# Two-layer graph network: sorted edge messages, batch and layer normalization

A Trainium2 kernel in raw Bass, and a series of changes to it. Each change is traced through the code, then its result is given.

The kernel runs two message-passing layers over N nodes of D features, in edge tiles of 512. Edges are put in key order by a counting sort: the tensor engine counts one-hot products, the vector engine forms prefix sums and places, and gpsimd scatters payload rows into sorted0 or, where dst is out of order, sorted1. For each layer the sync engine loads sorted edge rows, gpsimd gathers node rows and scatters one row per key, and the tensor, scalar and vector engines compute the messages. Between the layers, node tiles rotate through four slots of node_x and node_d for normalization and are stored to x1_tab and out. Each engine's block runs a series of software-pipelined loops, and counted semaphores order the engines and DMAs against each other.

## The inputs

The reference program's inputs, by name, type and shape:

~~~text
x: float32 [50000, 256]
src: int32 [25000]
dst: int32 [25000]
edge_attr_20: float32 [25000, 20]
L0_gnn_Wf1: float32 [20, 256]
L0_gnn_bf1: float32 [256]
L0_gnn_Wf2: float32 [256, 256]
L0_gnn_bf2: float32 [256]
L0_gnn_Wu1: float32 [256, 256]
L0_gnn_bu1: float32 [256]
L0_gnn_Wu2: float32 [256, 256]
L0_gnn_bu2: float32 [256]
L0_gnn_gamma: float32 [256]
L0_gnn_beta: float32 [256]
L1_gnn_theta_w: float32 [256, 256]
L1_gnn_theta_b: float32 [256]
L1_gnn_phi_w: float32 [256, 256]
L1_gnn_phi_b: float32 [256]
~~~

## The kernel

This version passes the check below. Parts that the changes do not touch are left out, as marked.

~~~python
from contextlib import ExitStack
import concourse.bass as bass
from concourse import mybir
F32 = mybir.dt.float32
BF16 = mybir.dt.bfloat16
I32 = mybir.dt.int32
U32 = mybir.dt.uint32
ALU = mybir.AluOpType
ACT = mybir.ActivationFunctionType
P = 128
SUB = 4
TE = SUB * P
LO = 256
ROUND = 1.5 * 2.0 ** 31
SKIP = 65536.0
EPS = 1e-5
class Tile:
    def __init__(self, c, unroll=1, k=None):
        self.c, self.unroll, self.k = c, unroll, k
        self.n = c if k is None else k * unroll + c
    def slot(self, m):
        return self.c % m
    def turn(self, m):
        return self.c // m if self.k is None else self.k * (self.unroll // m) + self.c // m
def pipeline(eng, count, unroll, stages):
    lags = max(lag for lag, _ in stages)
    def step(c, k=None):
        for lag, body in stages:
            if k is not None or 0 <= c - lag < count:
                body(Tile(c - lag, unroll, k))
    first = lags + max(unroll, 2)
    rounds = (count - first) // unroll
    for c in range(first):
        step(c)
    with eng.Fori(0, rounds) as k:
        for j in range(unroll):
            step(first + j, k)
    for c in range(first + rounds * unroll, count + lags):
        step(c)
def wait(eng, sem, value, most=None):
    if isinstance(value, int):
        if most is not None:
            value = min(value, most)
        if value <= 0:
            return
    eng.wait_ge(sem, value)
def build(nc, x, src, dst, attr, wf1, bf1, wf2, bf2, wu1, bu1, wu2, bu2, gamma, beta,
          theta_w, theta_b, phi_w, phi_b, out):
    N, D = x.shape
    E, G = attr.shape
    KC = D // P
    NT = -(-E // TE)
    COLS = NT * SUB
    EP = NT * TE
    PAD_KEY = N + 47
# ... lines 56 to 60 left out
    R = 5
    SLOTS = 4
    NN = N // (P * R)
    TAIL = N - NN * P * R
    ZR = 2 * R
    NZ = N // (P * ZR)
    assert TAIL <= P and N - NZ * P * ZR == TAIL
    ctx = ExitStack()
    with ctx:
        def sb(name, shape, dt=F32):
            return ctx.enter_context(nc.sbuf_tensor(name, shape, dt))
        def ps(name, shape, dt=F32):
            return ctx.enter_context(nc.psum_tensor(name, shape, dt))
        def sem(name):
            return ctx.enter_context(nc.semaphore(name))
        sorted0 = nc.dram_tensor("sorted0", (EP + 1, W0), F32).ap()
        sorted1 = nc.dram_tensor("sorted1", (EP + 1, W1), F32).ap()
        d_tab = nc.dram_tensor("d_tab", (N, D), F32).ap()
        x1_tab = nc.dram_tensor("x1_tab", (N, D), F32).ap()
# ... lines 80 to 161 left out
        pay0 = node_x_all[:, 0:COLS * W0].rearrange("p (t w) -> p t w", w=W0)
        gathered2 = node_d_all[:, 0:4 * SUB * D].rearrange("p (s g d) -> p s g d", s=4, g=SUB)
        stats = sb("stats", [P, SLOTS, R, 6])
        moment = sb("moment", [P, SLOTS, 5, R])
        spread = sb("spread", [P, SLOTS, 2, R])
        sd = sb("sd", [P, SLOTS, 2, R])
        inv = sb("inv", [P, SLOTS, 2, R])
        neg = sb("neg", [P, SLOTS, 2, R])
        bank = [ps(f"bank{i}", [P, TE]) for i in range(8)]
        s_pad = sem("padding_set")
# ... lines 172 to 175 left out
        s_w_in = sem("weights_loaded")
        s_zero = sem("zeros_made")
        s_fill = sem("d_tab_filled")
        s_prep = sem("vector_setup_step")
        s_w2 = sem("phi_minus_theta")
        s_wt = sem("weights_transposed")
        s_wt_used = sem("weights_copied")
        s_z0 = sem("z0_ready")
        s_h0 = sem("h0_in_psum")
        s_h0_v = sem("h0_step")
        s_pay0 = sem("payload0_laid_out")
        s_pay1 = sem("payload1_laid_out")
        def sort_sems(a):
            return {k: sem(f"{k}{a}") for k in (
                "split", "parts_c", "hot_c", "counted", "prefix", "offset", "base_in", "parts_s", "hot_s",
                "high_bank", "high_ready", "ready", "tab_hi_ready", "tab_ready", "added", "looked_up",
                "place_found", "place_ready", "pay_ready")} | {
                    "scattered": [sem(f"scattered{a}_{i}") for i in range(2)]}
        sort_s = [sort_sems(0), sort_sems(1)]
        def layer_sems(a, names):
            return {k: sem(f"{k}{a}") for k in names} | {
                "edges_in": [sem(f"edges_in{a}_{i}") for i in range(4)],
                "gathered": [sem(f"gathered{a}_{i}") for i in range(2)],
                "scattered": [sem(f"rows_scattered{a}_{i}") for i in range(2)]}
        l0 = layer_sems(0, ("key_bank", "key_row", "attr_bank", "attr_t", "h1_bank", "h1", "xt_bank", "xt",
                            "filt_bank", "msg", "same", "agg", "z_bank", "z", "h_bank", "d", "sq", "stats",
                            "tails", "tail_step", "ends"))
        l1 = layer_sems(1, ("key_bank", "key_row", "xt_bank", "xt", "xt2_bank", "xt2", "e_bank", "e", "same",
                            "best", "best_bank", "sum", "stats", "mv", "spread", "sd", "inv", "neg", "rows",
                            "tails", "tail_step", "ends"))
        s_sum = sem("column_sums")
        s_bn = sem("batch_norm_step")
        s_bn_sd = sem("batch_norm_sd")
        s_bn_v = sem("batch_norm_variance")
        nd = {k: sem(f"node_{k}") for k in ("step", "stats", "mv", "spread", "sd", "inv", "neg", "rows")}
        nd_in = [sem(f"node_in_{i}") for i in range(SLOTS)]
        nd_out = [sem(f"node_out_{i}") for i in range(SLOTS)]
# ... lines 213 to 218 left out
        next_rows = [t[1:EP + 1, :].rearrange("(t s p) w -> t p s w", s=SUB, p=P) for t in (sorted0, sorted1)]
        def node_tiles(t):
            return t[0:NN * P * R, :].rearrange("(t p r) d -> t p r d", p=P, r=R)
        WT = [W0, W1]
        KEY = [KEY0, KEY1]
        OTHER = [OTHER0, OTHER1]
        FULL = E // COLS
        REST = E - FULL * COLS
        def halves(a):
            return part_i[:, a, :].rearrange("p (t s) -> p t s", s=SUB)
        block = ctx.enter_context(nc.Block())
        @block.sync
        def _(sp):
            sp.wait_ge(s_pad, 1)
            for tile, slot, arr in ((key_i, 0, src), (key_i, 1, dst), (other_i, 0, dst), (other_i, 1, src)):
                sp.dma_start(tile[0:FULL, slot, :],
                             arr[0:FULL * COLS].rearrange("(p t) -> p t", t=COLS)).then_inc(s_key_in, 16)
                sp.dma_start(tile[FULL:FULL + 1, slot, 0:REST],
                             arr[FULL * COLS:E].rearrange("(p t) -> p t", p=1)).then_inc(s_key_in, 16)
            sp.dma_start(next_dst[0:FULL, :],
                         dst[1:FULL * COLS + 1].rearrange("(p t) -> p t", t=COLS)).then_inc(s_key_in, 16)
            sp.dma_start(next_dst[FULL:FULL + 1, 0:REST - 1],
                         dst[FULL * COLS + 1:E].rearrange("(p t) -> p t", p=1)).then_inc(s_key_in, 16)
            sp.dma_start(attr_s[0:FULL, :, :],
                         attr[0:FULL * COLS, :].rearrange("(p t) g -> p t g", t=COLS)).then_inc(s_attr_in, 16)
            sp.dma_start(attr_s[FULL:FULL + 1, 0:REST, :],
                         attr[FULL * COLS:E, :].rearrange("(p t) g -> p t g", p=1)).then_inc(s_attr_in, 16)
            sp.dma_start(wf1_s[:, :], wf1).then_inc(s_w_in, 16)
            for tile, w in ((wf2_s, wf2), (wu1_s, wu1), (wu2_s, wu2), (theta_n, theta_w), (phi_n, phi_w)):
                sp.dma_start(tile[:, :, :], w.rearrange("(c p) d -> p c d", p=P)).then_inc(s_w_in, 16)
            for j, b in enumerate((bf1, bf2, bu1, theta_b, phi_b)):
                sp.dma_start(cols[:, j, :], b.rearrange("(c p) -> p c", p=P),
                             allow_slow_non_contiguous=True).then_inc(s_w_in, 16)
            for j, b in enumerate((bu2, gamma, beta)):
                sp.dma_start(rows_b[:, j, :],
                             b.rearrange("(a d) -> a d", a=1).to_broadcast([P, D])).then_inc(s_w_in, 16)
            sp.wait_ge(s_const, 8)
            sp.dma_start(sorted0[EP:EP + 1, :], pad_row[:, :]).then_inc(s_pad_row, 16)
            sp.dma_start(sorted1[EP:EP + 1, :], pad_row[:, 0:W1]).then_inc(s_pad_row, 16)
            sp.wait_ge(s_pay1, 1)
            sp.wait_ge(s_order, 3)
            sp.dma_start(sorted1[0:EP, :].rearrange("(p t) w -> p (t w)", p=P),
                         pay1[:, :, :].rearrange("p t w -> p (t w)")).then_inc(s_in_order, 16)
            sp.wait_ge(s_zero, 1)
            zero_tiles = d_tab[0:NZ * P * ZR, :].rearrange("(t p r) d -> t p (r d)", p=P, r=ZR)
            with sp.Fori(0, NZ) as t:
                sp.dma_start(zero_tiles[t], node_d_all[:, 0:ZR * D]).then_inc(s_fill, 16)
            sp.dma_start(d_tab[NZ * P * ZR:N, :], node_d_all[0:TAIL, 0:D]).then_inc(s_fill, 16)
            def load_edges(a, ly):
                def body(t):
                    s = t.slot(4)
                    wait(sp, ly["key_bank"], t.n - 3)
                    wait(sp, ly["tails"], t.n - 3)
                    if a == 0:
                        wait(sp, ly["attr_bank"], t.n - 3)
                    wait(sp, ly["ends"], t.n - 3)
                    if t.k is None and t.c == 0:
                        for i in range(2 * (a == 0)):
                            sp.wait_ge(sort_s[a]["scattered"][i], 16 * SUB * ((NT + 1 - i) // 2))
                        sp.wait_ge(s_pad_row, 32)
                    sp.dma_start(edge[:, s, :, 0:WT[a]], sorted_rows[a][t.n]).then_inc(ly["edges_in"][s], 16)
                    sp.dma_start(next_key[:, s, :], next_rows[a][t.n][:, :, KEY[a]],
                                 allow_slow_non_contiguous=True).then_inc(ly["edges_in"][s], 16)
                return body
            pipeline(sp, NT, 4, [(0, load_edges(0, l0))])
            def load_nodes(t):
                s = t.slot(SLOTS)
                wait(sp, nd_out[s], t.turn(SLOTS) * 32)
                sp.dma_start(node_x[:, s, :, :], node_tiles(x)[t.n]).then_inc(nd_in[s], 16)
                sp.dma_start(node_d[:, s, :, :], node_tiles(d_tab)[t.n]).then_inc(nd_in[s], 16)
            sp.wait_ge(s_fill, 16 * (NZ + 1))
            for i in range(2):
                sp.wait_ge(l0["scattered"][i], 16 * SUB * ((NT + 1 - i) // 2))
            pipeline(sp, NN, SLOTS, [(0, load_nodes)])
            s = NN % SLOTS
            sp.wait_ge(nd_out[s], (NN // SLOTS) * 32)
            sp.dma_start(node_x[0:TAIL, s, 0, :], x[NN * P * R:N, :]).then_inc(nd_in[s], 16)
            sp.dma_start(node_d[0:TAIL, s, 0, :], d_tab[NN * P * R:N, :]).then_inc(nd_in[s], 16)
            sp.wait_ge(s_placed1, 1)
            pipeline(sp, NT, 4, [(0, load_edges(1, l1))])
        @block.gpsimd
        def _(pool):
            pool.memset(ones[:, :], 1.0).then_inc(s_const, 1)
            pool.memset(ident[:, :], 0.0).then_inc(s_const, 1)
            pool.memset(before[:, :], 1.0).then_inc(s_const, 1)
            pool.memset(pad_row[:, :], SKIP).then_inc(s_const, 1)
            pool.iota(iota_f[:, :], pattern=[[1, LO]], base=0, channel_multiplier=0,
                      allow_small_or_imprecise_dtypes=True).then_inc(s_const, 1)
# ... lines 307 to 313 left out
            def scatter_payload(a, so, table):
                def body(t):
                    s = t.slot(2)
                    pool.wait_ge(so["pay_ready"], t.n + 1)
                    pool.wait_ge(so["place_ready"], t.n + 1)
                    pool.nop(nofuse=True)
                    for g in range(SUB):
                        pool.indirect_dma_start(
                            out=table, out_offset=bass.IndirectOffsetOnAxis(
                                ap=place_i[:, s, g:g + 1].bitcast(U32), axis=0),
                            in_=pay_t[:, s, g, 0:WT[a]], in_offset=None).then_inc(so["scattered"][s], 16)
                return body
# ... lines 326 to 331 left out
                def body(t):
                    s = t.slot(2)
                    pool.wait_ge(ready[0], ready[1] * (t.n + 1))
                    pool.nop(nofuse=True)
                    for g in range(SUB):
                        pool.indirect_dma_start(
                            out=table, out_offset=bass.IndirectOffsetOnAxis(
                                ap=tail_i[:, t.slot(4), g:g + 1].bitcast(U32), axis=0),
                            in_=rows[:, s, g, :], in_offset=None, bounds_check=N - 1,
                            oob_is_err=False).then_inc(sems[s], 16)
                return body
            pipeline(pool, NT, 2, [(0, scatter_payload(0, sort_s[0], sorted0))])
            def gather0(t):
                s = t.slot(2)
                wait(pool, l0["xt_bank"], 2 * (t.n - 1))
                pool.wait_ge(l0["ends"], t.n + 1)
                pool.nop(nofuse=True)
                gather([ends_i[:, t.slot(4), 0, g:g + 1].bitcast(U32) for g in range(SUB)], x,
                       gathered[:, s], l0["gathered"][s])
            pool.wait_ge(s_fill, 16 * (NZ + 1))
            pipeline(pool, NT, 4, [(0, gather0), (3, scatter_tails(d_tab, (l0["d"], 2), d_rows, l0["scattered"]))])
            pool.wait_ge(s_in_order, 16)
            with pool.If(pool.value_load(out_of_order_i[0:1, 0:1]) > 0):
                pipeline(pool, NT, 2, [(0, scatter_payload(1, sort_s[1], sorted1))])
                for i in range(2):
                    pool.wait_ge(sort_s[1]["scattered"][i], 16 * SUB * ((NT + 1 - i) // 2))
            pool.sem_inc(s_placed1, 1)
            def gather1(t):
# ... lines 360 to 369 left out
            for s in range(SLOTS):
                pool.wait_ge(nd_out[s], 32 * ((NN + 1 + SLOTS - 1 - s) // SLOTS))
            pipeline(pool, NT, 4, [(0, gather1), (3, scatter_tails(out, (l1["rows"], 1), sq, l1["scattered"]))])
            for i in range(2):
# ... lines 374 to 378 left out
        def _(pe):
            def sort(a, so):
                pe.matmul(tab_bank[:, :], zeros_b[:, 0:P], zeros_b[:, :], start=True, stop=False, skip_group_check=True)
                def add_counts(s, last_sem):
                    for g in range(SUB):
                        for c in range(2):
                            mm = pe.matmul(tab_bank[:, c * LO:(c + 1) * LO], hot_hi[:, s, g, c * P:(c + 1) * P],
                                           hot_lo[:, s, g, :], start=False, stop=(g == SUB - 1 and c == 1),
                                           skip_group_check=True)
                    mm.then_inc(last_sem, 1)
                def count(t):
                    pe.wait_ge(so["hot_c"], t.n + 1)
                    add_counts(t.slot(2), so["counted"])
                pipeline(pe, NT, 2, [(0, count)])
                pe.wait_ge(so["prefix"], 4)
                pe.matmul(off_bank[:, 0:2], before[:, :], tot[:, :], start=True, stop=False, skip_group_check=True)
                pe.matmul(off_bank[:, 1:2], ones[:, 0:P], tot[:, 0:1], start=False, stop=True,
                          skip_group_check=True).then_inc(so["offset"], 1)
                pe.wait_ge(so["prefix"], 7)
                pe.matmul(tab_bank[:, 0:LO], ident[:, :], base[:, 0, :], start=True, stop=False, skip_group_check=True)
                pe.matmul(tab_bank[:, LO:2 * LO], ident[:, :], base[:, 1, :], start=False, stop=False,
                          skip_group_check=True).then_inc(so["base_in"], 1)
                def high_rows(t):
                    wait(pe, so["high_ready"], t.n - 1)
                    for g in range(SUB):
                        mm = pe.transpose(high_bank[t.slot(2)][:, g * P:(g + 1) * P],
                                          high_b[:, bass.ds(t.n * SUB + g, 1)].to_broadcast([P, P]), ident_b[:, :])
                    mm.then_inc(so["high_bank"], 1)
                def look_up(t):
                    s = t.slot(2)
                    pe.wait_ge(so["tab_ready"], t.n + 1)
                    pe.wait_ge(so["hot_s"], t.n + 1)
                    add_counts(s, so["added"])
                    pe.wait_ge(so["ready"], t.n + 1)
                    wait(pe, so["place_found"], t.n - 1)
                    for g in range(SUB):
                        to = bank[4 + 2 * s + g // 2][:, (g % 2) * LO:(g % 2 + 1) * LO]
                        for c in range(2):
                            hot = hot_hi_t[:, s, c, g * P:(g + 1) * P]
                            pe.matmul(to, hot, tab_hi[:, s, c * LO:(c + 1) * LO], start=(c == 0), stop=False)
                            pe.matmul(to, hot, tab_lo[:, s, c * LO:(c + 1) * LO], start=False, stop=False)
                        for e in range(g + 1):
                            mm = pe.matmul(to, earlier[:, s, e, g * P:(g + 1) * P], hot_lo[:, s, e, :],
                                           start=False, stop=(e == g))
                    mm.then_inc(so["looked_up"], 1)
                pipeline(pe, NT, 2, [(0, high_rows), (1, look_up)])
            pe.wait_ge(s_const, 8)
            pe.wait_ge(s_const_v, 4)
            pe.wait_ge(s_order, 2)
            pe.matmul(bank[7][:, 0:1], ones[:, 0:P], out_of_order[:, 0:1], start=True, stop=True).then_inc(s_order_pe, 1)
            pe.wait_ge(s_w_in, 16 * 14)
# ... lines 430 to 441 left out
            pe.wait_ge(s_h0_v, 2)
            pe.wait_ge(s_order, 3)
            sort(0, sort_s[0])
            pe.wait_ge(sort_s[0]["place_found"], NT)
            L = l0
            def keys_attrs(t):
                wait(pe, L["msg"], 2 * (t.n - 1))
                wait(pe, L["key_row"], t.n)
                pe.wait_ge(L["edges_in"][t.slot(4)], 32 * t.turn(4) + 32)
                for g in range(SUB):
                    mm = pe.transpose(bank[4][:, g * P:(g + 1) * P],
# ... lines 453 to 495 left out
            def filter_out(t):
                s = t.slot(2)
                pe.wait_ge(L["gathered"][s], 64 * t.turn(2) + 64)
                for c in range(KC):
                    if c == 0:
# ... lines 501 to 517 left out
            pipeline(pe, NT, 4, [(0, keys_attrs), (2, update_in), (3, update_out), (0, filter_in), (1, filter_out)])
            pe.wait_ge(L["stats"], NT)
            for j, acc in enumerate((acc_d, acc_q)):
                for g in range(SUB):
# ... lines 522 to 525 left out
            with pe.If(pe.value_load(out_of_order_i[0:1, 0:1]) > 0):
                sort(1, sort_s[1])
                pe.wait_ge(sort_s[1]["place_found"], NT)
            M = l1
            def edge_rows(t):
                s = t.slot(2)
                pe.wait_ge(M["gathered"][s], 128 * t.turn(2) + 128)
                for c in range(KC):
                    wait(pe, M["xt"], 2 * (t.n - 1) + c + 1)
# ... lines 535 to 562 left out
            def best_rows(t):
                s = t.slot(2)
                pe.wait_ge(M["best"], 2 * (t.n + 1))
                for j in range(2):
# ... lines 567 to 573 left out
                    mm.then_inc(M["best_bank"], 1)
            pipeline(pe, NT, 4, [(2, best_rows), (0, edge_rows), (1, edge_mlp)])
        @block.scalar
        def _(act):
            act.wait_ge(s_w_in, 16 * 14)
            act.wait_ge(s_const, 8)
            for c in range(KC):
                mm = act.activation(z0_wide[:, c, :], before[:, :], ACT.Silu, scale=0.0, bias=cols[:, 2, c:c + 1])
            mm.then_inc(s_z0, 1)
            act.wait_ge(s_wt, 1)
            for j, w in enumerate((w_dst, w_src)):
                for c in range(KC):
                    act.copy(w[:, c, :], bank[1 + 2 * j + c][:, 0:D]).then_inc(s_wt_used, 1)
            act.wait_ge(s_attr_in, 32)
            act.copy(pay0[:, :, 0:G], attr_s[:, :, :]).then_inc(s_pay0, 1)
            def sort(a, so, pay):
                def high_copy(t):
                    s = t.slot(2)
                    act.wait_ge(so["high_bank"], t.n + 1)
                    wait(act, so["ready"], t.n - 1)
                    act.copy(high_row[:, s, :], high_bank[s]).then_inc(so["high_ready"], 1)
                def lay_out(t):
                    s = t.slot(2)
                    wait(act, so["scattered"][s], 64 * t.turn(2))
                    act.copy(pay_t[:, s, :, 0:WT[a]],
                             pay[:, bass.ds(t.n * SUB, SUB), :]).then_inc(so["pay_ready"], 1)
                pipeline(act, NT, 2, [(0, high_copy), (1, lay_out)])
            act.wait_ge(s_pay0, 2)
            act.wait_ge(s_pay1, 1)
            act.wait_ge(s_order, 3)
            sort(0, sort_s[0], pay0)
            L = l0
            def keys_attrs(t):
                s = t.slot(2)
                wait(act, L["same"], t.n - 1)
                if not (t.k is None and t.c == 0):
                    act.wait_ge(L["key_row"], t.n)
                    act.copy(key_row[:, s, 0:1], key_row[:, 1 - s, TE:TE + 1])
                act.wait_ge(L["key_bank"], t.n + 1)
                act.copy(key_row[:, s, 1:TE + 1], bank[4][:, :]).then_inc(L["key_row"], 1)
                act.wait_ge(L["attr_bank"], t.n + 1)
                act.copy(attr_t[:, :], bank[5][0:G, :]).then_inc(L["attr_t"], 1)
            def silu_z(t):
                s = t.slot(2)
# ... lines 618 to 621 left out
            def squares(t):
                s = t.slot(2)
                wait(act, L["stats"], t.n - 1)
                for g in range(SUB):
                    if g % 2 == 0:
# ... lines 627 to 636 left out
            def copy_xt(t):
                s = t.slot(2)
                wait(act, L["msg"], 2 * (t.n - 1))
                for c in range(KC):
                    act.wait_ge(L["xt_bank"], 2 * t.n + c + 1)
                    act.copy(xt[:, s, c, :], bank[1 + c][:, :]).then_inc(L["xt"], 1)
            pipeline(act, NT, 4, [(0, keys_attrs), (2, silu_z), (3, squares), (0, silu_h1), (1, copy_xt)])
            act.wait_ge(s_bn_v, 1)
            act.activation(bn_tmp[:, :], bn_tmp[:, :], ACT.Sqrt).then_inc(s_bn_sd, 1)
            def roots(t, rows=P, r=R):
                s = t.slot(SLOTS)
                act.wait_ge(nd["spread"], t.n + 1)
                act.activation(sd[0:rows, s, :, 0:r], spread[0:rows, s, :, 0:r], ACT.Sqrt).then_inc(nd["sd"], 1)
            def norm_rows(t, rows=P, r=R):
                s = t.slot(SLOTS)
                act.wait_ge(nd["neg"], t.n + 1)
                for j in range(r):
                    act.activation(node_x[0:rows, s, j, :], node_d[0:rows, s, j, :], ACT.Identity,
                                   scale=inv[0:rows, s, 1, j:j + 1], bias=neg[0:rows, s, 1, j:j + 1])
                for j in range(r):
                    mm = act.activation(node_d[0:rows, s, j, :], node_d[0:rows, s, j, :], ACT.Identity,
                                        scale=inv[0:rows, s, 0, j:j + 1], bias=neg[0:rows, s, 0, j:j + 1])
                mm.then_inc(nd["rows"], 1)
            def store_nodes(t):
                s = t.slot(SLOTS)
                act.wait_ge(nd["rows"], t.n + 1)
                act.dma_start(node_tiles(x1_tab)[t.n], node_d[:, s, :, :]).then_inc(nd_out[s], 16)
                act.dma_start(node_tiles(out)[t.n], node_x[:, s, :, :]).then_inc(nd_out[s], 16)
            pipeline(act, NN, SLOTS, [(0, roots), (1, norm_rows), (2, store_nodes)])
            roots(Tile(NN), TAIL, 1)
            norm_rows(Tile(NN), TAIL, 1)
            s = NN % SLOTS
            act.wait_ge(nd["rows"], NN + 1)
            act.dma_start(x1_tab[NN * P * R:N, :], node_d[0:TAIL, s, 0, :]).then_inc(nd_out[s], 16)
            act.dma_start(out[NN * P * R:N, :], node_x[0:TAIL, s, 0, :]).then_inc(nd_out[s], 16)
            with act.If(act.value_load(out_of_order_i[0:1, 0:1]) > 0):
                sort(1, sort_s[1], pay1)
            M = l1
            def best_norm(t):
                s = t.slot(2)
                act.wait_ge(M["spread"], t.n + 1)
                act.activation(sd[:, s, 0, 0:SUB], spread[:, s, 0, 0:SUB], ACT.Sqrt).then_inc(M["sd"], 1)
                act.wait_ge(M["neg"], t.n + 1)
                wait(act, M["scattered"][s], 64 * t.turn(2))
                for g in range(SUB):
                    mm = act.activation(sq[:, s, g, :], d_rows[:, s, g, :], ACT.Identity,
                                        scale=inv[:, s, 0, g:g + 1], bias=neg[:, s, 0, g:g + 1])
                mm.then_inc(M["rows"], 1)
            def copies(t):
                s = t.slot(2)
                wait(act, M["e_bank"], 2 * (t.n - 1))
                for c in range(KC):
                    act.wait_ge(M["xt_bank"], 2 * t.n + c + 1)
                    act.copy(xt[:, s, c, :], bank[1 + c][:, :]).then_inc(M["xt"], 1)
                for c in range(KC):
                    act.wait_ge(M["xt2_bank"], 2 * t.n + c + 1)
                    act.copy(xt2[:, s, c, :], bank[3 + c][:, :]).then_inc(M["xt2"], 1)
                wait(act, M["same"], t.n - 1)
                if not (t.k is None and t.c == 0):
                    act.wait_ge(M["key_row"], t.n)
                    act.copy(key_row[:, s, 0:1], key_row[:, 1 - s, TE:TE + 1])
                act.wait_ge(M["key_bank"], t.n + 1)
                act.copy(key_row[:, s, 1:TE + 1], bank[7][:, :]).then_inc(M["key_row"], 1)
            def relu_e(t):
                s = t.slot(2)
                wait(act, M["best"], 2 * (t.n - 1))
                for o in range(KC):
                    act.wait_ge(M["e_bank"], 2 * t.n + o + 1)
                    act.activation(zt[:, s, o, :], bank[5 + o][:, :], ACT.Relu, bias=cols[:, 5, o:o + 1]).then_inc(M["e"], 1)
            pipeline(act, NT, 4, [(0, copies), (2, best_norm), (1, relu_e)])
        @block.vector
        def _(dve):
            dve.memset(key_i[:, :, :], PAD_KEY)
            dve.memset(next_dst[:, :], PAD_KEY)
            dve.memset(attr_s[:, :, :], 0.0)
            dve.memset(other_i[:, :, :], 0).then_inc(s_pad, 1)
            dve.memset(node_d_all[:, 0:ZR * D], 0.0).then_inc(s_zero, 1)
            dve.memset(zeros_b[:, :], 0.0).then_inc(s_const_v, 1)
            dve.memset(acc_d[:, :, :], 0.0)
            dve.memset(acc_q[:, :, :], 0.0)
            dve.memset(pay0[:, :, G:W0], 0.0)
            dve.memset(pay1[:, :, :], 0.0)
            dve.memset(key_row[:, 0, 0:1], -1.0).then_inc(s_prep, 1)
            dve.wait_ge(s_const, 8)
            dve.tensor_copy(iota_b[:, :], iota_f[:, :]).then_inc(s_const_v, 1)
            dve.tensor_copy(ident_b[:, :], ident[:, :]).then_inc(s_const_v, 1)
# ... lines 723 to 726 left out
            def split(a, so):
                dve.tensor_scalar(part_i[:, 0, :], key_i[:, a, :], 8, None, ALU.logical_shift_right)
                dve.tensor_scalar(part_i[:, 1, :], key_i[:, a, :], LO - 1, None, ALU.bitwise_and).then_inc(so["split"], 1)
                dve.wait_ge(so["split"], 1)
                dve.tensor_copy(part_f[:, :, 0, :], halves(0))
                dve.tensor_copy(high_b[:, :], part_i[:, 0, :])
                dve.tensor_copy(part_f[:, :, 1, :], halves(1)).then_inc(so["split"], 1)
                dve.wait_ge(so["split"], 2)
            def one_hots(t, so, parts_sem, hot_sem):
# ... lines 736 to 742 left out
                mm.then_inc(so[hot_sem], 1)
            def sort(a, so):
                def count(t):
                    wait(dve, so["counted"], t.n - 1)
                    one_hots(t, so, "parts_c", "hot_c")
                pipeline(dve, NT, 2, [(0, count)])
                dve.wait_ge(so["counted"], NT)
                dve.tensor_copy(cnt_s[:, :, :], tab_bank[:, :].rearrange("p (c k) -> p c k", c=2)).then_inc(so["prefix"], 1)
                dve.wait_ge(so["prefix"], 1)
                for c in range(2):
                    mm = dve.tensor_tensor_scan(incl[:, c, :], ones[:, :], cnt_s[:, c, :], 0.0, ALU.mult, ALU.add)
                mm.then_inc(so["prefix"], 1)
                dve.wait_ge(so["prefix"], 2)
                dve.tensor_tensor(base[:, :, :], incl[:, :, :], cnt_s[:, :, :], ALU.subtract).then_inc(so["prefix"], 1)
                dve.tensor_copy(tot[:, :], incl[:, :, LO - 1]).then_inc(so["prefix"], 1)
                dve.wait_ge(so["offset"], 1)
                dve.tensor_copy(off[:, :], off_bank[:, 0:2]).then_inc(so["prefix"], 1)
                dve.wait_ge(so["prefix"], 5)
                for c in range(2):
                    dve.tensor_scalar(base[:, c, :], base[:, c, :], off[:, c:c + 1], None, ALU.add).then_inc(so["prefix"], 1)
                def prepare(t):
                    s = t.slot(2)
                    wait(dve, so["looked_up"], t.n - 1)
                    one_hots(t, so, "parts_s", "hot_s")
                    dve.wait_ge(so["high_ready"], t.n + 1)
                    for c in range(2):
                        dve.tensor_scalar(hot_hi_t[:, s, c, :], high_row[:, s, :], row_id[:, c:c + 1], None, ALU.is_equal)
                    for e in range(SUB):
                        mm = dve.scalar_tensor_tensor(
                            out=earlier[:, s, e, e * P:(e + 1) * P], in0=high_row[:, s, e * P:(e + 1) * P],
                            scalar=parts[:, s, 0, e:e + 1], in1=before_b[:, :], op0=ALU.is_equal, op1=ALU.mult)
                        if e < SUB - 1:
                            mm = dve.tensor_scalar(earlier[:, s, e, (e + 1) * P:TE], high_row[:, s, (e + 1) * P:TE],
                                                   parts[:, s, 0, e:e + 1], None, ALU.is_equal)
                    mm.then_inc(so["ready"], 1)
                def read_table(t):
                    s = t.slot(2)
                    if t.k is None and t.c == 0:
                        dve.wait_ge(so["base_in"], 1)
                    else:
                        dve.wait_ge(so["added"], t.n)
                    wait(dve, so["looked_up"], t.n - 1)
                    dve.tensor_scalar(tab_hi[:, s, :], tab_bank[:, :], ROUND, ROUND, ALU.add,
                                      ALU.subtract).then_inc(so["tab_hi_ready"], 1)
                    dve.wait_ge(so["tab_hi_ready"], t.n + 1)
                    dve.tensor_tensor(tab_lo[:, s, :], tab_bank[:, :], tab_hi[:, s, :],
                                      ALU.subtract).then_inc(so["tab_ready"], 1)
                def find_place(t):
                    s = t.slot(2)
                    dve.wait_ge(so["looked_up"], t.n + 1)
                    for g in range(SUB):
                        mm = dve.tensor_tensor_reduce(
                            out=picked[:, g, :], in0=bank[4 + 2 * s + g // 2][:, (g % 2) * LO:(g % 2 + 1) * LO],
                            in1=hot_lo[:, s, g, :], scale=1.0, scalar=0.0, op0=ALU.mult, op1=ALU.add,
                            accum_out=place_f[:, s, g:g + 1])
                    mm.then_inc(so["place_found"], 1)
                    dve.wait_ge(so["place_found"], t.n + 1)
                    wait(dve, so["scattered"][s], 64 * t.turn(2))
                    dve.tensor_copy(place_i[:, s, :], place_f[:, s, :]).then_inc(so["place_ready"], 1)
                pipeline(dve, NT, 2, [(1, read_table), (2, find_place), (0, prepare)])
            dve.tensor_copy(pay0[:, :, KEY0], key_i[:, 0, :])
            dve.tensor_copy(pay0[:, :, OTHER0], other_i[:, 0, :]).then_inc(s_pay0, 1)
            dve.tensor_tensor(inversions[:, :], key_i[:, 1, :], next_dst[:, :], ALU.is_gt).then_inc(s_order, 1)
            dve.wait_ge(s_order, 1)
            dve.tensor_reduce(out_of_order[:, 0:1], inversions[:, :], mybir.AxisListType.X, ALU.add).then_inc(s_order, 1)
            dve.wait_ge(s_order_pe, 1)
            dve.tensor_scalar(out_of_order_i[:, 0:1], bank[7][:, 0:1], 1.0, None, ALU.min).then_inc(s_order, 1)
            dve.tensor_copy(pay1[:, :, KEY1], key_i[:, 1, :])
            dve.tensor_copy(pay1[:, :, OTHER1], other_i[:, 1, :])
            dve.tensor_copy(pay1[:, :, OTHER1 + 1], other_i[:, 0, :]).then_inc(s_pay1, 1)
            split(0, sort_s[0])
            dve.wait_ge(s_w_in, 16 * 14)
            dve.tensor_tensor(phi_n[:, :, :], phi_n[:, :, :], theta_n[:, :, :], ALU.subtract).then_inc(s_w2, 1)
            dve.tensor_tensor(cols[:, 5, :], cols[:, 3, :], cols[:, 4, :], ALU.add)
            dve.wait_ge(s_h0, 1)
            dve.tensor_tensor(h0[:, :], bank[5][:, 0:D], rows_b[:, 0, :], ALU.add).then_inc(s_h0_v, 1)
            dve.wait_ge(s_h0_v, 1)
            dve.tensor_tensor(shift[:, :], rows_b[:, 0, :], h0[:, :], ALU.subtract).then_inc(s_h0_v, 1)
            sort(0, sort_s[0])
            def ends(t, L, other, n):
                q = t.slot(4)
                wait(dve, L["gathered"][t.slot(2)], 64 * n * (t.turn(2) - 1))
                dve.wait_ge(L["edges_in"][q], 32 * t.turn(4) + 32)
                dve.tensor_copy(ends_i[:, q, 0:n, :], edge[:, q, :, other:other + n].rearrange("p g n -> p n g")).then_inc(L["ends"], 1)
            def tails(t, L, key):
                q = t.slot(4)
                wait(dve, L["scattered"][t.slot(2)], 64 * (t.turn(2) - 1))
                dve.wait_ge(L["edges_in"][q], 32 * t.turn(4) + 32)
                dve.tensor_tensor(goes_on[:, :], edge[:, q, :, key], next_key[:, q, :], ALU.is_equal).then_inc(L["tail_step"], 1)
                dve.wait_ge(L["tail_step"], 2 * t.n + 1)
                dve.scalar_tensor_tensor(out=tail_f[:, q, :], in0=goes_on[:, :], scalar=SKIP, in1=edge[:, q, :, key],
                                         op0=ALU.mult, op1=ALU.add).then_inc(L["tail_step"], 1)
                dve.wait_ge(L["tail_step"], 2 * t.n + 2)
                dve.tensor_scalar(is_last[:, q, :], tail_f[:, q, :], N - 0.5, None, ALU.is_lt)
                dve.tensor_copy(tail_i[:, q, :], tail_f[:, q, :]).then_inc(L["tails"], 1)
            def compare_keys(t, L):
                s = t.slot(2)
                dve.wait_ge(L["key_row"], t.n + 1)
                dve.tensor_tensor(same[:, s, :], key_row[:, s, 1:TE + 1], key_row[:, s, 0:TE], ALU.is_equal).then_inc(L["same"], 1)
            L = l0
            def d_and_stats(t):
                s, q = t.slot(2), t.slot(4)
                wait(dve, L["scattered"][s], 64 * t.turn(2))
                wait(dve, L["sq"], 4 * (t.n - 1))
                for j in range(2):
                    dve.wait_ge(L["h_bank"], 2 * t.n + j + 1)
                    dve.tensor_tensor(d_rows[:, s, 2 * j:2 * j + 2, :],
                                      bank[2 + j][:, :].rearrange("p (g d) -> p g d", g=2),
                                      shift[:, :].rearrange("p (a d) -> p a d", a=1).to_broadcast([P, 2, D]),
                                      ALU.add).then_inc(L["d"], 1)
                wait(dve, L["stats"], t.n)
                for g in range(SUB):
                    if g % 2 == 0:
                        dve.wait_ge(L["d"], 2 * t.n + g // 2 + 1)
                    dve.scalar_tensor_tensor(out=acc_d[:, g, :], in0=d_rows[:, s, g, :], scalar=is_last[:, q, g:g + 1],
                                             in1=acc_d[:, g, :], op0=ALU.mult, op1=ALU.add)
                dve.wait_ge(L["sq"], 4 * (t.n + 1))
                dve.tensor_tensor(acc_q[:, :, :], acc_q[:, :, :], sq[:, s, :, :], ALU.add).then_inc(L["stats"], 1)
            def keys0(t):
                tails(t, L, KEY0)
                compare_keys(t, L)
# ... lines 864 to 896 left out
            def moments(sem_of, t, s, rows, r):
                st = stats[0:rows, s, 0:r, :].rearrange("p r k -> p k r")
                mo = moment[0:rows, s, :, 0:r]
                dve.wait_ge(sem_of["stats"], t.n + 1)
                dve.tensor_tensor(mo[:, 0, :], st[:, 1, :], st[:, 4, :], ALU.add)
                dve.tensor_tensor(mo[:, 1, :], st[:, 1, :], st[:, 4, :], ALU.subtract)
# ... lines 903 to 910 left out
            def node(t, rows=P, r=R):
                s = t.slot(SLOTS)
                xr, dr = node_x[0:rows, s, 0:r, :], node_d[0:rows, s, 0:r, :]
                def wide(v):
                    return v[0:rows, :].rearrange("p (a d) -> p a d", a=1).to_broadcast([rows, r, D])
                dve.wait_ge(nd_in[s], 32 * t.turn(SLOTS) + 32)
                dve.tensor_tensor(dr, dr, wide(bn_scale), ALU.mult).then_inc(nd["step"], 1)
                dve.wait_ge(nd["step"], 3 * t.n + 1)
                dve.scalar_tensor_tensor(out=dr, in0=xr, scalar=2.0, in1=dr, op0=ALU.mult, op1=ALU.add).then_inc(nd["step"], 1)
                dve.wait_ge(nd["step"], 3 * t.n + 2)
                dve.tensor_tensor(dr, dr, wide(bn_shift), ALU.add).then_inc(nd["step"], 1)
                dve.wait_ge(nd["step"], 3 * t.n + 3)
                for j in range(r):
                    mm = dve.bn_stats(stats[0:rows, s, j, :], node_d[0:rows, s, j, :])
                mm.then_inc(nd["stats"], 1)
                moments(nd, t, s, rows, r)
                dve.tensor_scalar(spread[0:rows, s, 0, 0:r], moment[0:rows, s, 4, 0:r], EPS, None, ALU.add)
                dve.tensor_scalar(spread[0:rows, s, 1, 0:r], moment[0:rows, s, 4, 0:r], 1.0 + EPS, EPS * EPS,
                                  ALU.mult, ALU.add).then_inc(nd["spread"], 1)
            def node_scales(t, rows=P, r=R):
                s = t.slot(SLOTS)
                dve.wait_ge(nd["sd"], t.n + 1)
                dve.reciprocal(inv[0:rows, s, :, 0:r], sd[0:rows, s, :, 0:r]).then_inc(nd["inv"], 1)
                dve.wait_ge(nd["inv"], t.n + 1)
                for j in range(2):
                    mm = dve.scalar_tensor_tensor(out=neg[0:rows, s, j, 0:r], in0=moment[0:rows, s, 0, 0:r], scalar=-0.5,
                                                  in1=inv[0:rows, s, j, 0:r], op0=ALU.mult, op1=ALU.mult)
                mm.then_inc(nd["neg"], 1)
            pipeline(dve, NN, SLOTS, [(0, node), (1, node_scales)])
            node(Tile(NN), TAIL, 1)
# ... lines 941 to 944 left out
            M = l1
            dve.memset(key_row[:, 0, 0:1], -1.0).then_inc(s_prep, 1)
            dve.wait_ge(s_prep, 2)
            def last_rows(t):
# ... lines 949 to 955 left out
                for g in range(SUB):
                    dve.wait_ge(M["sum"], 2 * t.n + g // 2 + 1)
                    mm = dve.bn_stats(stats[:, s, g, :], d_rows[:, s, g, :])
                mm.then_inc(M["stats"], 1)
                moments(M, t, s, P, SUB)
                dve.tensor_scalar(spread[:, s, 0, 0:SUB], moment[:, s, 4, 0:SUB], EPS, None, ALU.add).then_inc(M["spread"], 1)
# ... lines 962 to 981 left out
_INS = ['x', 'src', 'dst', 'edge_attr_20', 'L0_gnn_Wf1', 'L0_gnn_bf1', 'L0_gnn_Wf2', 'L0_gnn_bf2', 'L0_gnn_Wu1',
        'L0_gnn_bu1', 'L0_gnn_Wu2', 'L0_gnn_bu2', 'L0_gnn_gamma', 'L0_gnn_beta', 'L1_gnn_theta_w', 'L1_gnn_theta_b',
        'L1_gnn_phi_w', 'L1_gnn_phi_b']
_OUTS = [((50000, 256), 'float32')]
def kernel(**inputs):
# ... lines 987 to 992 left out
    for name in _INS:
        a = _np.ascontiguousarray(inputs[name])
        arrays[f"in_{name}_dram"] = a
        args.append(nc.dram_tensor(f"in_{name}_dram", a.shape, _mybir.dt.from_np(a.dtype), kind="ExternalInput").ap())
    for i, (shape, dtype) in enumerate(_OUTS):
        dt = _mybir.dt.from_np(_np.dtype(dtype))
        args.append(nc.dram_tensor(f"out_{i}_dram", shape, dt, kind="ExternalOutput").ap())
# ... lines 1000 to 1003 left out
~~~

## The check

Each version is built for the chip and then run in the instruction-level simulator with its race detector on. The run must end, and the outputs must be finite and agree with the reference within bounds. A version can fail by a data race (a PSUM bank conflict among them), a semaphore race, a deadlock, NaN or inf, wrong values, a read of memory that it has not written, or a refusal by the build. The simulator fills memory that was never written with NaN and refuses most reads of bytes that still belong to an earlier tile.

## Change 1, to the kernel above

~~~diff
--- before.py
+++ after.py
@@ -287,6 +287,7 @@
                 sp.dma_start(node_x[:, s, :, :], node_tiles(x)[t.n]).then_inc(nd_in[s], 16)
                 sp.dma_start(node_d[:, s, :, :], node_tiles(d_tab)[t.n]).then_inc(nd_in[s], 16)
             sp.wait_ge(s_fill, 16 * (NZ + 1))
+            sp.wait_ge(l0["stats"], NT)
             for i in range(2):
                 sp.wait_ge(l0["scattered"][i], 16 * SUB * ((NT + 1 - i) // 2))
             pipeline(sp, NN, SLOTS, [(0, load_nodes)])
@@ -840,6 +841,7 @@
                 dve.wait_ge(L["key_row"], t.n + 1)
                 dve.tensor_tensor(same[:, s, :], key_row[:, s, 1:TE + 1], key_row[:, s, 0:TE], ALU.is_equal).then_inc(L["same"], 1)
             L = l0
+            dve.wait_ge(s_fill, 16 * (NZ + 1))
             def d_and_stats(t):
                 s, q = t.slot(2), t.slot(4)
                 wait(dve, L["scattered"][s], 64 * t.turn(2))
~~~

The change adds a sync-engine wait for l0["stats"] to reach NT before load_nodes, and a vector-engine wait for all of s_fill before the layer 0 edge work. Two things are to be checked: whether l0["stats"] can reach NT without anything the sync engine issues after its wait, and whether s_fill can reach 16 * (NZ + 1) without anything the vector engine issues after its wait.

`d_and_stats` adds 1 to `L["stats"]` per tile, and the tensor engine already holds `pe.wait_ge(L["stats"], NT)` behind its layer 0 pipeline, so NT is the full count. What sync supplies to these tiles, the fills and `load_edges(0, l0)`, is issued above its new wait. The printed waits of `d_and_stats` are on scattered, sq, h_bank, d and stats of layer 0, which engines other than sync, and their DMAs, raise. Below the wait, sync raises nd_in and `l1["edges_in"]`. nd_in is awaited in `node`, which the vector engine runs after layer 0, and `l1["edges_in"]` belongs to layer 1. So the count reaches NT with sync stopped there.

With N = 50000, NZ is 39: forty fills at 16 give 640, exactly the value awaited. Ahead of them sync needs s_pad, `s_const` at 8, s_pay1, `s_order` at 3 and s_zero. gpsimd raises s_const. The vector engine raises the rest before `sort(0, sort_s[0])`, the third s_order through s_order_pe from the tensor engine. The new vector wait stands after that sort, so all forty fills can land while it holds.

Verdict: it passes the check.

Result: the version passed the check.

## Change 2, to the kernel above

~~~diff
--- before.py
+++ after.py
@@ -255,15 +255,10 @@
             sp.wait_ge(s_const, 8)
             sp.dma_start(sorted0[EP:EP + 1, :], pad_row[:, :]).then_inc(s_pad_row, 16)
             sp.dma_start(sorted1[EP:EP + 1, :], pad_row[:, 0:W1]).then_inc(s_pad_row, 16)
-            sp.wait_ge(s_pay1, 1)
-            sp.wait_ge(s_order, 3)
-            sp.dma_start(sorted1[0:EP, :].rearrange("(p t) w -> p (t w)", p=P),
-                         pay1[:, :, :].rearrange("p t w -> p (t w)")).then_inc(s_in_order, 16)
             sp.wait_ge(s_zero, 1)
-            zero_tiles = d_tab[0:NZ * P * ZR, :].rearrange("(t p r) d -> t p (r d)", p=P, r=ZR)
-            with sp.Fori(0, NZ) as t:
-                sp.dma_start(zero_tiles[t], node_d_all[:, 0:ZR * D]).then_inc(s_fill, 16)
-            sp.dma_start(d_tab[NZ * P * ZR:N, :], node_d_all[0:TAIL, 0:D]).then_inc(s_fill, 16)
+            with sp.Fori(0, NN) as t:
+                sp.dma_start(node_tiles(d_tab)[t], node_d[:, 0, :, :]).then_inc(s_fill, 16)
+            sp.dma_start(d_tab[NN * P * R:N, :], node_d[0:TAIL, 0, 0, :]).then_inc(s_fill, 16)
             def load_edges(a, ly):
                 def body(t):
                     s = t.slot(4)
@@ -273,7 +268,7 @@
                         wait(sp, ly["attr_bank"], t.n - 3)
                     wait(sp, ly["ends"], t.n - 3)
                     if t.k is None and t.c == 0:
-                        for i in range(2 * (a == 0)):
+                        for i in range(2):
                             sp.wait_ge(sort_s[a]["scattered"][i], 16 * SUB * ((NT + 1 - i) // 2))
                         sp.wait_ge(s_pad_row, 32)
                     sp.dma_start(edge[:, s, :, 0:WT[a]], sorted_rows[a][t.n]).then_inc(ly["edges_in"][s], 16)
@@ -282,19 +277,26 @@
                 return body
             pipeline(sp, NT, 4, [(0, load_edges(0, l0))])
             def load_nodes(t):
-                s = t.slot(SLOTS)
-                wait(sp, nd_out[s], t.turn(SLOTS) * 32)
+                s = t.slot(2)
+                wait(sp, nd_out[s], t.turn(2) * 32)
                 sp.dma_start(node_x[:, s, :, :], node_tiles(x)[t.n]).then_inc(nd_in[s], 16)
                 sp.dma_start(node_d[:, s, :, :], node_tiles(d_tab)[t.n]).then_inc(nd_in[s], 16)
-            sp.wait_ge(s_fill, 16 * (NZ + 1))
+            def store_nodes(t):
+                s = t.slot(2)
+                sp.wait_ge(nd["rows"], (t.n + 1) * 1)
+                sp.dma_start(node_tiles(x1_tab)[t.n], node_d[:, s, :, :]).then_inc(nd_out[s], 16)
+                sp.dma_start(node_tiles(out)[t.n], node_x[:, s, :, :]).then_inc(nd_out[s], 16)
+            sp.wait_ge(s_fill, 16 * (NN + 1))
             for i in range(2):
                 sp.wait_ge(l0["scattered"][i], 16 * SUB * ((NT + 1 - i) // 2))
-            pipeline(sp, NN, SLOTS, [(0, load_nodes)])
-            s = NN % SLOTS
-            sp.wait_ge(nd_out[s], (NN // SLOTS) * 32)
+            pipeline(sp, NN, 2, [(0, load_nodes), (1, store_nodes)])
+            s = NN % 2
+            sp.wait_ge(nd_out[s], (NN // 2) * 32)
             sp.dma_start(node_x[0:TAIL, s, 0, :], x[NN * P * R:N, :]).then_inc(nd_in[s], 16)
             sp.dma_start(node_d[0:TAIL, s, 0, :], d_tab[NN * P * R:N, :]).then_inc(nd_in[s], 16)
-            sp.wait_ge(s_placed1, 1)
+            sp.wait_ge(nd["rows"], NN + 1)
+            sp.dma_start(x1_tab[NN * P * R:N, :], node_d[0:TAIL, s, 0, :]).then_inc(nd_out[s], 16)
+            sp.dma_start(out[NN * P * R:N, :], node_x[0:TAIL, s, 0, :]).then_inc(nd_out[s], 16)
             pipeline(sp, NT, 4, [(0, load_edges(1, l1))])
         @block.gpsimd
         def _(pool):
~~~

The change rewrites the sync queue: it drops the DMA from pay1 to sorted1, fills d_tab in NN tiles, rotates two node slots, stores nodes itself, and waits on sort_s[1]["scattered"] instead of s_placed1. Two things are to be checked: whether s_in_order and sort_s[1]["scattered"] reach every value waited for, and whether node slots and nd_in and nd_out counts agree with the other engines.

The deleted DMA carried the increment that `pool.wait_ge(s_in_order, 16)` needs, and `sort_s[1]["scattered"]` rises only inside gpsimd's `pool.If`. For the nodes, `load_nodes` now raises `nd_in[0]` and `nd_in[1]`, while `node` still waits on `nd_in[t.slot(SLOTS)]` with four slots, so its third tile has no load. Both are faults, but gpsimd reaches s_in_order only after its layer 0 pipeline, and `node` runs after the layer 0 edge work.

An earlier wait decides. N = 50000 gives NN = 78 and NZ = 39. Sync now issues 78 + 1 = 79 fills, raising s_fill to 79 * 16 = 1264. gpsimd keeps `pool.wait_ge(s_fill, 16 * (NZ + 1))`, which is 640, in front of `gather0` and `scatter_tails`.

The value 640 is the contribution of 40 fills out of 79, or of partial increments from more of them. The Trainium skill (DMA: Bandwidth & Descriptors) says that several DMAs in flight on one semaphore can fill the count before an earlier one has landed. The wait names no definite set of fills, so a late zero fill can overwrite rows already scattered into d_tab.

Verdict: it fails with a semaphore race.

Result: the version failed with a semaphore race.

~~~text
SemaphoreRace: Pool (I-464) waits for semaphore $107 d_tab_filled >= 640, which can be met by SP (I-92) (incremented it to 16), SP (I-92) (incremented it to 32), SP (I-92) (incremented it to 48), SP (I-92) (incremented it to 64), SP (I-92) (incremented it to 80), SP (I-92) (incremented it to 96), SP (I-92) (incremented it to 112), SP (I-92) (incremented it to 128), SP (I-92) (incremented it to 144), SP (I-92) (incremented it to 160), SP (I-92) (incremented it to 176), SP (I-92) (incremented it to 192), SP (I-92) (incremented it to 208), SP (I-92) (incremented it to 224), SP (I-92) (incremented it to 240), SP (I-92) (incremented it to 256), SP (I-92) (incremented it to 272), SP (I-92) (incremented it to 288), SP (I-92) (incremented it to 304), SP (I-92) (incremented it to 320), SP (I-92) (incremented it to 336), SP (I-92) (incremented it to 352), SP (I-92) (incremented it to 368), SP (I-92) (incremented it to 384), SP (I-92) (incremented it to 400), SP (I-92) (incremented it to 416), SP (I-92) (incremented it to 432), SP (I-92) (incremented it to 448), SP (I-92) (incremented it to 464), SP (I-92) (incremented it to 480), SP (I-92) (incremented it to 496), SP (I-92) (incremented it to 512), SP (I-92) (incremented it to 528), SP (I-92) (incremented it to 544), SP (I-92) (incremented [cut]
~~~

## Change 3, to the kernel above

~~~diff
--- before.py
+++ after.py
@@ -644,11 +644,11 @@
             act.wait_ge(s_bn_v, 1)
             act.activation(bn_tmp[:, :], bn_tmp[:, :], ACT.Sqrt).then_inc(s_bn_sd, 1)
             def roots(t, rows=P, r=R):
-                s = t.slot(SLOTS)
+                s = t.slot(2)
                 act.wait_ge(nd["spread"], t.n + 1)
                 act.activation(sd[0:rows, s, :, 0:r], spread[0:rows, s, :, 0:r], ACT.Sqrt).then_inc(nd["sd"], 1)
             def norm_rows(t, rows=P, r=R):
-                s = t.slot(SLOTS)
+                s = t.slot(2)
                 act.wait_ge(nd["neg"], t.n + 1)
                 for j in range(r):
                     act.activation(node_x[0:rows, s, j, :], node_d[0:rows, s, j, :], ACT.Identity,
@@ -657,20 +657,10 @@
                     mm = act.activation(node_d[0:rows, s, j, :], node_d[0:rows, s, j, :], ACT.Identity,
                                         scale=inv[0:rows, s, 0, j:j + 1], bias=neg[0:rows, s, 0, j:j + 1])
                 mm.then_inc(nd["rows"], 1)
-            def store_nodes(t):
-                s = t.slot(SLOTS)
-                act.wait_ge(nd["rows"], t.n + 1)
-                act.dma_start(node_tiles(x1_tab)[t.n], node_d[:, s, :, :]).then_inc(nd_out[s], 16)
-                act.dma_start(node_tiles(out)[t.n], node_x[:, s, :, :]).then_inc(nd_out[s], 16)
-            pipeline(act, NN, SLOTS, [(0, roots), (1, norm_rows), (2, store_nodes)])
+            pipeline(act, NN, 2, [(0, roots), (0, norm_rows)])
             roots(Tile(NN), TAIL, 1)
             norm_rows(Tile(NN), TAIL, 1)
-            s = NN % SLOTS
-            act.wait_ge(nd["rows"], NN + 1)
-            act.dma_start(x1_tab[NN * P * R:N, :], node_d[0:TAIL, s, 0, :]).then_inc(nd_out[s], 16)
-            act.dma_start(out[NN * P * R:N, :], node_x[0:TAIL, s, 0, :]).then_inc(nd_out[s], 16)
-            with act.If(act.value_load(out_of_order_i[0:1, 0:1]) > 0):
-                sort(1, sort_s[1], pay1)
+            sort(1, sort_s[1], pay1)
             M = l1
             def best_norm(t):
                 s = t.slot(2)
@@ -707,10 +697,9 @@
         @block.vector
         def _(dve):
             dve.memset(key_i[:, :, :], PAD_KEY)
-            dve.memset(next_dst[:, :], PAD_KEY)
             dve.memset(attr_s[:, :, :], 0.0)
             dve.memset(other_i[:, :, :], 0).then_inc(s_pad, 1)
-            dve.memset(node_d_all[:, 0:ZR * D], 0.0).then_inc(s_zero, 1)
+            dve.memset(node_d[:, 0, :, :], 0.0).then_inc(s_zero, 1)
             dve.memset(zeros_b[:, :], 0.0).then_inc(s_const_v, 1)
             dve.memset(acc_d[:, :, :], 0.0)
             dve.memset(acc_q[:, :, :], 0.0)
~~~

The change gives the scalar engine two node slots, removes its node stores, makes its sort(1, sort_s[1], pay1) unconditional, drops the memset of next_dst, and zeroes node_d[:, 0, :, :] instead of node_d_all[:, 0:ZR * D]. Two things are to be checked: whether every element of next_dst is written before the inversions comparison reads it, and whether nd_out reaches the counts that load_nodes and gpsimd await.

Two DMAs write next_dst: `next_dst[0:FULL, :]` and `next_dst[FULL:FULL + 1, 0:REST - 1]`. REST is `E - FULL * COLS`, smaller than COLS, so in partition FULL at least the columns from REST - 1 to COLS - 1 get nothing. The dropped `dve.memset(next_dst[:, :], PAD_KEY)` was what filled them. The comparison `dve.tensor_tensor(inversions[:, :], key_i[:, 1, :], next_dst[:, :], ALU.is_gt)` reads all 128 partitions and all COLS columns, so it reads unwritten elements, and the out-of-order flag would depend on stale bytes.

For nd_out, the increments stood in the removed `store_nodes` and tail stores. `load_nodes` at tile 4 returns to slot 0 with turn 1 and waits for 32, and gpsimd waits for every slot, so this is a second fault. The smaller memset is a third: it zeroes 5 * 256 = 1280 of the 2560 elements per partition that the fills read.

The comparison is met first. It gives the first s_order increment, and sync waits for `s_order` at 3 before the fills, which precede the node loads.

Verdict: it reads memory that it has not written, or goes out of bounds.

Result: the version read memory that it had not written, or went out of bounds.

~~~text
RuntimeError: Attempt to read data for sbuf tensor next_dst (id: 36) accessed memory that's partially uninitialized
~~~
